# Two-layer graph attention, mixture of experts and a recurrence feature

A Trainium2 kernel in raw Bass, and a series of changes to it. Each change is traced through the code, then its result is given.

The sync queue streams weight halves into the eight slots of `raw`; `raw_in` counts each slot's arrivals, and `used` tells the queue when a slot's matmuls have finished. Tensor multiplies the transposed activations `xT`, and later the attention and expert operands, into the eight PSUM banks of `ps`, while Vector and Scalar copy results out and do the elementwise work. In the expert rounds Scalar and Vector, with GpSimd taking one grain in four, split each weight into a high and a low float32r part, and Tensor multiplies both. Every engine runs its own queue, and all ordering between engines comes from explicit semaphore waits. `xT` is filled twice, once from the first `turn_x` for the first attention layer and once from the second for the gate.

## The inputs

The reference program's inputs, by name, type and shape:

~~~text
x: float32 [128, 768]
src: int32 [4096]
dst: int32 [4096]
L0_gnn_W1: float32 [768, 6144]
L0_gnn_a_src1: float32 [8, 768]
L0_gnn_a_dst1: float32 [8, 768]
L0_gnn_b1: float32 [6144]
L0_gnn_W2: float32 [6144, 768]
L0_gnn_a_src2: float32 [1, 768]
L0_gnn_a_dst2: float32 [1, 768]
L0_gnn_b2: float32 [768]
L0_ffn_Wg: float32 [768, 8]
L0_ffn_bg: float32 [8]
L0_ffn_W1: float32 [8, 768, 3072]
L0_ffn_b1: float32 [8, 3072]
L0_ffn_W2: float32 [8, 3072, 768]
L0_ffn_b2: float32 [8, 768]
L0_ffn_Wv: float32 [768]
L0_ffn_bv: float32 []
L0_ffn_Wm: float32 [768]
L0_ffn_bm: float32 []
L0_ffn_Wo: float32 [2, 768]
L0_ffn_bo: float32 [768]
L0_ffn_bk_scale: float32 []
~~~

## The kernel

This version passes the check below. Parts that the changes do not touch are left out, as marked.

~~~python
import concourse.bass as bass
from concourse import mybir
from contextlib import ExitStack
P = 128
N = 128
D = 768
HEADS = 8
EDGES = 4096
EXPERTS = 8
HID = 3072
KT = D // P
HB = D // 2
QU = HID // D
CAP = 64
ROUNDS = EXPERTS
SLOTS = 8
GRAINS = 4
POOL_GRAIN = 2
VECTOR_GRAINS = (0, 1, 3)
KEEP = 12
EPS = 1e-5
VMAX = 3.0
FCLAMP = 10.0
NEG = -1e30
FAR = 1e18
CL = 8
CH = N // CL
BACK = 32
CP = BACK + CH
CHUNK_SCALE = 2.3 ** -CL
GROUP = 4
SMALL = 10
GNN_HALVES = 2 * 2 * HEADS
ROUND_HALVES = 2 * 2 * QU
EARLY = 3
ATONCE = 6
WARM = (6, 4, 9, 13, 2, 9, 4, 6, 4, 4)
UNITS = [("up", 0), ("up", 1), ("down", 0), ("up", 2), ("down", 1), ("up", 3), ("down", 2), ("down", 3)]
def gnn_moe_kernel(nc, x, src, dst, gw1, gas1, gad1, gb1, gw2, gas2, gad2, gb2,
                   wg, bg, w1, b1, w2, b2, wv, bv, wm, bm, wo, bo, bks, out):
    f32, f32r, bf16, i32 = mybir.dt.float32, mybir.dt.float32r, mybir.dt.bfloat16, mybir.dt.int32
    ALU, ACT = mybir.AluOpType, mybir.ActivationFunctionType
    AX = mybir.AxisListType.X
    V, S, G, T = nc.vector, nc.scalar, nc.gpsimd, nc.tensor
    ctx = ExitStack()
    with ctx:
        ctx.enter_context(nc.allow_non_contiguous_dma(reason="the gate's columns, 768 words each"))
        def sem(name):
            return ctx.enter_context(nc.semaphore(name))
        base = (nc.sbuf_base + 31) // 32 * 32
        ctx.enter_context(nc.sbuf_tensor("slab", [P, (nc.sbuf_usable_end - base - 64) // 4], f32))
        top = [base]
        def size(shape, dt):
            n = 2 if dt == bf16 else 4
            for s in shape[1:]:
                n *= s
            return (n + 31) // 32 * 32
        def place(name, shape, dt=f32):
            t = nc.alloc_sbuf_tensor_at(name, shape, dt, offset=top[0])
            top[0] += size(shape, dt)
            return t
        def region(tenants):
            first, end, got = top[0], top[0], []
            for tensors in tenants:
                top[0] = first
                got += [place(*t) for t in tensors]
                end = max(end, top[0])
            top[0] = end
            return got
        raw = place("raw", [P, SLOTS, 3, D])
        h_sb, whi, wlo = region([
            [("h_sb", [P, HEADS, D])],
            [("whi", [P, GRAINS, 3, HB], f32r), ("wlo", [P, GRAINS, 3, HB], f32r)]])
        (src_hot, dst_hot, early_rows, eluT, gathered, upper, biased, active, hidden,
         y_sb, ffn, place_now, place_T) = region([
             [("src_hot", [P, 8, P], bf16), ("dst_hot", [P, 8, P], bf16), ("early_rows", [1, 3, 2, D])],
             [("eluT", [P, HEADS * KT, P])],
             [("gathered", [P, KT, P], f32r), ("upper", [P, 2, D]), ("biased", [P, KT, CAP]),
              ("active", [P, KT, CAP]), ("hidden", [P, 2, KT, P], f32r), ("y_sb", [P, D]),
              ("ffn", [P, D]), ("place_now", [P, P]), ("place_T", [P, P])]])
        (rows, cf_w, cf_v, cf_t, cf_m, cf_mm, cf_s, cf_x, cf_n, cf_p, cf_b, cf_y, cf_th, cf_q, cf_r, cf_a,
# ... lines 82 to 163 left out
        ps = ctx.enter_context(nc.psum_tensor("ps", [P, 8, 512], f32))
        def col(i, n=1):
            return small[:, i:i + n]
        SUM, MEAN, VAR, RSTD, MX, SS, RS = 0, 1, 2, 3, 4, 12, 20
        TOPP, VSUM, SCORE, VCOL, SMAX, IDX = 28, 29, 30, 32, 33, 34
# ... lines 169 to 208 left out
        def used_in(r, pos):
            return GRAINS * (2 * HEADS + 2 * QU * r + pos)
        def blocks(t):
            return t.rearrange("p (b c) -> p b c", b=2)
        block = ctx.enter_context(nc.Block())
        @block.sync
        def _(sp):
            def gnn_half(n):
                unit, half = n // 2, n % 2
                if unit < HEADS:
                    rows_ = gw1[half * 3 * P:(half + 1) * 3 * P, unit * D:(unit + 1) * D]
                else:
                    at = (unit - HEADS) * D + half * 3 * P
                    rows_ = gw2[at:at + 3 * P, :]
                return rows_.rearrange("(k p) c -> p k c", p=P)
            sp.dma_start(x_sb[:, :], x).then_inc(x_in, 16)
            for n in range(GNN_HALVES):
                if n >= SLOTS:
                    sp.wait_ge(used, 2 * (n - SLOTS + 1))
                sp.dma_start(raw[:, n % SLOTS, :, :], gnn_half(n)).then_inc(raw_in[n % SLOTS], 16)
                if n == 0:
                    for j, vectors in enumerate((gas1, gad1)):
                        sp.dma_start(early_rows[0:1, :, j, :], vectors[0:EARLY, :].unsqueeze(0)).then_inc(early_in, 16)
            def load_round(r, e, first=False):
                for i in range(ROUND_HALVES):
                    kind, q = UNITS[i // 2]
                    half = i % 2
                    if kind == "up":
                        view = w1[e, half * 3 * P:(half + 1) * 3 * P, q * D:(q + 1) * D]
                    else:
                        view = w2[e, q * D + half * 3 * P:q * D + (half + 1) * 3 * P, :]
                    if first and i < SLOTS:
                        sp.wait_ge(used, 2 * (GNN_HALVES + i - SLOTS + 1))
                    elif half == 0:
                        sp.wait_ge(lo_ready, 3 * (2 * QU * r + (i - SLOTS) // 2) + 2)
                    elif first:
                        sp.wait_ge(lo_ready, 3 * ((i - SLOTS) // 2) + 3)
                        sp.wait_ge(lo_pool, (i - SLOTS) // 2 + 1)
                    else:
                        sp.wait_ge(used, used_in(r, (i - SLOTS) // 2 + 1))
                    sp.dma_start(raw[:, i % SLOTS, :, :],
                                 view.rearrange("(k p) c -> p k c", p=P)).then_inc(raw_in[i % SLOTS], 16)
            load_round(0, 0, first=True)
            with sp.Fori(1, ROUNDS) as r:
                load_round(r, r)
            sp.wait_ge(route_ready, 1)
            rounds = sp.value_load(route[0:1, 0:1], min_val=ROUNDS, max_val=ROUNDS + 1)
            expert = sp.value_load(route[0:1, 1:2], min_val=0, max_val=EXPERTS - 1)
            with sp.If(rounds > ROUNDS):
                load_round(ROUNDS, expert)
            sp.end_ifs()
            sp.wait_ge(final_ready, 1)
            sp.dma_start(out, xc[:, :]).then_inc(out_done, 16)
            sp.wait_ge(out_done, 16)
        @block.gpsimd
        def _(pool):
            pairs = [(gas1[h:h + 1, :], gad1[h:h + 1, :]) for h in range(HEADS)]
            pairs += [(gas2, gad2), (gb2, bo), (wo[0:1, :], wo[1:2, :]), (wv, wv)]
            targets = [att2_rows, bias_rows, wo_rows, wv_rows]
            def split_last(r, pos):
                slot = (2 * pos + 1) % SLOTS
                pool.wait_ge(hi_ready, GRAINS * (2 * QU * r + pos) + POOL_GRAIN + 1)
                G.tensor_tensor(wlo[:, POOL_GRAIN, :, :], raw[:, slot, :, 0:HB], whi[:, POOL_GRAIN, :, :].bitcast(f32),
                                ALU.subtract).then_inc(lo_pool, 1)
            G.iota(free_i[:, :], pattern=[[1, P]], base=0, channel_multiplier=0).then_inc(iota_done, 1)
# ... lines 274 to 278 left out
            def fetch(i, landed):
                for j in range(2):
                    pool.dma_start(places[i][:, j, :], pairs[i][j]).then_inc(landed, 16)
# ... lines 282 to 285 left out
            G.tensor_tensor(col(RSTD), col(VAR), half_pow[:, :], ALU.pow).then_inc(rstd_ready, 1)
            pool.wait_ge(early_in, 32)
            for i in range(len(pairs)):
                if i >= EARLY:
                    pool.wait_ge(row_in, 32 * (max(i, HEADS - 1 if i >= ATONCE else ATONCE - 1) - EARLY + 1))
                if 2 <= i < HEADS:
                    pool.wait_ge(alpha_used, i - 1)
# ... lines 293 to 322 left out
            def round_(r, first=0):
                for pos in range(first, 2 * QU):
                    split_last(r, pos)
# ... lines 326 to 333 left out
        def _(act):
            act.dma_start(edges_i[:, 0, :], src.rearrange("(p j) -> p j", p=P)).then_inc(edges_in, 16)
            act.dma_start(edges_i[:, 1, :], dst.rearrange("(p j) -> p j", p=P)).then_inc(edges_in, 16)
            for target, view in (
                    (gb1_rows[:, :], gb1.rearrange("(j p) -> j p", p=P)),
                    (b1_rows[:, 0, :], b1[0:4, :].rearrange("e (j p) -> (e j) p", p=P)),
                    (b1_rows[:, 1, :], b1[4:8, :].rearrange("e (j p) -> (e j) p", p=P)),
                    (b2_sb[:, :], b2),
                    (gate_w[:, :, 0:EXPERTS], wg.rearrange("(k p) e -> p k e", p=P)),
                    (gate_w[:, :, EXPERTS:EXPERTS + 1], wm.rearrange("(k p) e -> p k e", p=P)),
                    (gate_b[:, 0:EXPERTS], bg.to_broadcast([P, EXPERTS])),
                    (gate_b[:, EXPERTS:EXPERTS + 1], bm.to_broadcast([P, 1])),
                    (bv_c[:, :], bv.to_broadcast([P, 1])),
                    (bk_c[:, :], bks.to_broadcast([P, 1]))):
                act.dma_start(target, view).then_inc(small_in, 16)
            def split_high(r, pos, j):
                half, b = j // 2, j % 2
                slot = (2 * pos + half) % SLOTS
                if b == 0:
                    act.wait_ge(raw_in[slot], 16 * (GNN_HALVES // SLOTS + 2 * r + (2 * pos + half) // SLOTS + 1))
                S.copy(whi[:, j, :, :], raw[:, slot, :, b * HB:(b + 1) * HB]).then_inc(hi_ready, 1)
            def take_head(h):
                act.wait_ge(used, GRAINS * (h + 1))
                b = 2 * (h % 2)
                S.activation(blocks(h_sb[:, h, :]), ps[:, b:b + 2, 0:HB], ACT.Identity,
                             scale=col(RSTD)).then_inc(h_ready, 1)
            def exponents(a, n):
                act.wait_ge(att_shift, a + 1)
                S.activation(att_p[:, 0:n, :], att_e[:, 0:n, :], ACT.Exp).then_inc(att_exp, 1)
            def elu_exponent(k):
                act.wait_ge(elu_in, k + 1)
                S.activation(elu_e[:, k % 2, :, :], elu_e[:, k % 2, :, :], ACT.Exp).then_inc(elu_exp, 1)
            act.wait_ge(rstd_ready, 1)
            for h in range(4):
                take_head(h)
            act.wait_ge(bias_done, 1)
            S.copy(gb1_T[:, :], ps[:, 4, 0:HEADS * KT])
            S.copy(b1_T[:, 0:EXPERTS, :].rearrange("p (g e) j -> p g (e j)", g=2),
                   ps[:, 4, 192:384].rearrange("p (g j) -> p g j", g=2)).then_inc(bias_ready, 1)
            take_head(4)
            exponents(0, GROUP)
            take_head(5)
            take_head(6)
            for k in range(4):
                elu_exponent(k)
            take_head(7)
            for k in range(4, 8):
                elu_exponent(k)
            exponents(1, GROUP)
            for k in range(8, 16):
                elu_exponent(k)
            act.wait_ge(alpha_used, HEADS)
            act.wait_ge(agg_done, 2 * HEADS)
            for j in range(GRAINS):
                split_high(0, 0, j)
            act.wait_ge(used, GRAINS * 2 * HEADS)
            S.copy(blocks(h2_sb[:, :]), ps[:, 0:2, 0:HB]).then_inc(h2_ready, 1)
            act.wait_ge(att_shift, 3)
            S.activation(att_p[:, 0, :], att_e[:, 0, :], ACT.Exp, bias=col(MX)).then_inc(att_exp, 1)
            act.wait_ge(xT_done, 4)
            S.copy(xT[:, 3:KT, :].rearrange("p k t -> p (k t)"), ps[:, 6, 0:HB]).then_inc(xT_second, 1)
            act.wait_ge(gate_in, 1)
            S.activation(prob[:, :], prob[:, :], ACT.Exp)
            S.activation(col(SCORE), logit[:, EXPERTS:EXPERTS + 1], ACT.Exp, scale=-1.0).then_inc(gate_exp, 1)
            S.preload_act_table(ACT.Gelu_apprx_tanh)
            act.wait_ge(rank_done, 1)
            act.wait_ge(place_ready, 1)
            S.copy(place_T[:, :], ps[:, 7, 128:256]).then_inc(hot_T_ready, 1)
            def round_(r, first=False):
                def split_highs(pos, grains):
                    for j in grains:
                        act.wait_ge(used, used_in(r, pos - 1) + j + 1)
                        split_high(r, pos, j)
                def take_upper(q):
                    act.wait_ge(used, used_in(r, UNITS.index(("up", q)) + 1))
                    b = 2 * (q % 2)
                    S.copy(blocks(upper[:, q % 2, :]), ps[:, b:b + 2, 0:HB]).then_inc(upper_ready, 1)
                def gelu(q):
                    act.wait_ge(biased_ready, QU * r + q + 1)
                    S.activation(active[:, :, :], biased[:, :, :], ACT.Gelu_apprx_tanh).then_inc(gelu_done, 1)
                for pos, (kind, q) in enumerate(UNITS):
                    if first and pos == 0:
                        continue
# ... lines 417 to 425 left out
                    if first and pos == 1:
                        act.wait_ge(b2_ready, 1)
                        take_y(0)
                    if pos == 2:
                        act.wait_ge(place_turned, r + 1)
                        S.copy(place_T[:, :], ps[:, 5, HB:512]).then_inc(place_T_ready, 1)
            def take_y(n):
                act.wait_ge(used, used_in(n, 0))
                S.copy(blocks(y_sb[:, :]), ps[:, 6:8, 0:HB]).then_inc(y_ready, 1)
            round_(0, first=True)
            act.wait_ge(route_ready, 1)
            rounds = act.value_load(route[0:1, 0:1], min_val=ROUNDS, max_val=ROUNDS + 1)
            with act.Fori(1, rounds) as r:
                round_(r)
            take_y(rounds)
            act.wait_ge(last_dot, 1)
            S.activation(blocks(ffn[:, :]), ps[:, 4:6, 0:HB], ACT.Identity, scale=col(TOPP)).then_inc(last_scaled, 1)
            act.wait_ge(spread, HEADS + 3)
            act.wait_ge(minus_ready, 1)
            S.activation(wo_rows[:, 0, :], wo_rows[:, 0, :], ACT.Identity, scale=bk_c[:, :])
            S.activation(wo_rows[:, 1, :], wo_rows[:, 1, :], ACT.Identity, scale=minus_bk[:, :]).then_inc(wo_scaled, 1)
        @block.vector
        def _(dve):
            steps = [0]
            def step(ins):
                steps[0] += 1
                ins.then_inc(dve_step, 1)
                dve.wait_ge(dve_step, steps[0])
# ... lines 454 to 461 left out
            V.tensor_scalar(e8[:, :], free_f[:, 0:EXPERTS], -float(EXPERTS), None, ALU.add)
            for copy in range(2):
                V.tensor_scalar(slot_no[:, copy, :], free_f[:, 0:CAP], 1.0, None, ALU.add)
            step(V.tensor_scalar(ident[:, :], free_f[:, :], part_f[:, :], None, ALU.is_equal))
            V.tensor_tensor(fold[:, :], ident[:, 0:CAP], ident[:, CAP:2 * CAP], ALU.add).then_inc(consts, 1)
            def normalise(source, i):
                step(V.tensor_scalar(col(MEAN), col(SUM), 1.0 / D, None, ALU.mult))
                V.tensor_scalar(xc[:, :], source[:, :], col(MEAN), None, ALU.subtract).then_inc(xc_ready, 1)
                dve.wait_ge(xc_ready, i)
                step(V.tensor_tensor_reduce(out=xn[:, :], in0=xc[:, :], in1=xc[:, :], scale=1.0, scalar=0.0,
                                            op0=ALU.mult, op1=ALU.add, accum_out=col(SS)))
                V.tensor_scalar(col(VAR), col(SS), 1.0 / D, EPS, ALU.mult, ALU.add).then_inc(var_ready, 1)
            def take_xT(i):
                dve.wait_ge(xT_done, 2 * i - 1)
                V.tensor_copy(xT[:, 0:3, :].rearrange("p k t -> p (k t)"), ps[:, 5, 0:HB]).then_inc(xT_first, 1)
                if i == 1:
                    dve.wait_ge(xT_done, 2)
                    V.tensor_copy(xT[:, 3:KT, :].rearrange("p k t -> p (k t)"), ps[:, 6, 0:HB]).then_inc(xT_first, 1)
            dve.wait_ge(x_in, 16)
            step(V.reduce_sum(col(SUM), x_sb[:, :], AX))
            normalise(x_sb, 1)
            take_xT(1)
            dve.wait_ge(edges_in, 32)
            step(V.tensor_copy(edges_f[:, :, :], edges_i[:, :, :]))
            def hot_edges(c):
                if c:
                    dve.wait_ge(hot_used, c)
                for j, target in ((0, src_hot), (1, dst_hot)):
                    last = V.tensor_tensor(target[:, :, :], free_f[:, :].unsqueeze(1).to_broadcast([P, 8, P]),
                                           edges_f[:, j, 8 * c:8 * c + 8].unsqueeze(2).to_broadcast([P, 8, P]),
                                           ALU.is_equal)
                last.then_inc(hot_ready, 1)
            def take_counts():
                dve.wait_ge(hot_used, 4)
                V.tensor_copy(counts[:, :], ps[:, 7, 0:P])
                step(V.tensor_scalar(mask_bias[:, :], ps[:, 7, 0:P], 0.0, NEG, ALU.is_equal, ALU.mult))
            def head_alpha(h):
                dve.wait_ge(h_ready, h + 1)
                dve.wait_ge(spread, h + 1)
                for j in range(2):
                    dot = V.tensor_tensor_reduce(out=xc[:, :], in0=h_sb[:, h, :], in1=att_rows[:, h % 2, j, :],
                                                 scale=1.0, scalar=0.0, op0=ALU.mult, op1=ALU.add,
                                                 accum_out=alpha[:, j, h:h + 1])
                    if j == 0:
                        step(dot)
                dot.then_inc(alpha_used, 1)
                dve.wait_ge(alpha_used, h + 1)
            def attention(a, n, dst_alpha, turned_at):
                R = ps[:, 4, 0:n * P].rearrange("p (h s) -> p h s", h=n)
                shape = [P, n, P]
                e, p = att_e[:, 0:n, :], att_p[:, 0:n, :]
                dve.wait_ge(att_scores, a + 1)
                step(V.tensor_tensor(p, R, dst_alpha.unsqueeze(2).to_broadcast(shape), ALU.add))
                step(V.scalar_tensor_tensor(out=e, in0=p, scalar=0.2, in1=p, op0=ALU.mult, op1=ALU.max))
                step(V.tensor_tensor(e, e, mask_bias[:, :].unsqueeze(1).to_broadcast(shape), ALU.add))
                step(V.reduce_max(col(MX, n), e, AX))
                V.tensor_tensor(e, e, col(MX, n).unsqueeze(2).to_broadcast(shape), ALU.subtract).then_inc(att_shift, 1)
                dve.wait_ge(att_exp, a + 1)
                step(V.tensor_tensor(p, p, counts[:, :].unsqueeze(1).to_broadcast(shape), ALU.mult))
                step(V.reduce_sum(col(SS, n), p, AX))
                step(V.reciprocal(col(RS, n), col(SS, n)))
                V.tensor_tensor(p, p, col(RS, n).unsqueeze(2).to_broadcast(shape), ALU.mult).then_inc(att_prob, 1)
                dve.wait_ge(att_turned, a + 1)
                V.tensor_copy(att_T[:, 0:n, :].rearrange("p h s -> p (h s)"), turned_at).then_inc(att_ready, 1)
            def split_low(r, pos, j):
                half, b = j // 2, j % 2
                slot = (2 * pos + half) % SLOTS
                dve.wait_ge(hi_ready, GRAINS * (2 * QU * r + pos) + j + 1)
                V.tensor_tensor(wlo[:, j, :, :], raw[:, slot, :, b * HB:(b + 1) * HB],
                                whi[:, j, :, :].bitcast(f32), ALU.subtract).then_inc(lo_ready, 1)
            def elu(k):
                shape = [P, 3, P]
                y, e = elu_y[:, k % 2, :, :], elu_e[:, k % 2, :, :]
                dve.wait_ge(agg_done, k + 1)
                if k >= 2:
                    dve.wait_ge(elu_ready, k - 1)
                step(V.tensor_tensor(y, ps[:, 5 + k % 2, 0:HB].rearrange("p (j t) -> p j t", j=3),
                                     gb1_T[:, 3 * k:3 * k + 3].unsqueeze(2).to_broadcast(shape), ALU.add))
                V.tensor_scalar(e, y, 0.0, None, ALU.min).then_inc(elu_in, 1)
                step(V.tensor_scalar(y, y, 0.0, None, ALU.max))
                if k % 8:
                    elu_out(k - 1)
            def elu_out(k):
                dve.wait_ge(elu_exp, k + 1)
                V.scalar_tensor_tensor(out=eluT[:, 3 * k:3 * k + 3, :], in0=elu_e[:, k % 2, :, :], scalar=-1.0,
                                       in1=elu_y[:, k % 2, :, :], op0=ALU.add, op1=ALU.add).then_inc(elu_ready, 1)
# ... lines 548 to 652 left out
            V.reciprocal(col(TOPP), col(SS))
            def take_gathered(r_done, bank):
                dve.wait_ge(gather_done, r_done)
                view = ps[:, bank, 0:HB].rearrange("p (k j) -> p k j", k=KT)
                V.tensor_copy(gathered[:, :, 0:CAP], view).then_inc(gathered_ready, 1)
                dve.wait_ge(gathered_ready, 2 * r_done - 1)
                V.tensor_tensor(gathered[:, :, CAP:P], view, gathered[:, :, 0:CAP].bitcast(f32),
                                ALU.subtract).then_inc(gathered_ready, 1)
# ... lines 661 to 667 left out
            def take_threshold():
                dve.wait_ge(thr_done, 1)
                V.tensor_scalar(keep[:, :], col(SCORE), ps[:, 4, P:P + 1], None, ALU.is_ge).then_inc(keep_ready, 1)
            def prepare_end():
                dve.wait_ge(small_in, 16 * SMALL)
                dve.wait_ge(keep_ready, 1)
                V.tensor_scalar(minus_bk[:, :], bk_c[:, :], -1.0, None, ALU.mult).then_inc(minus_ready, 1)
                V.tensor_scalar(own_step[:, :], step_mask[:, :], keep[:, :], None, ALU.mult)
                step(V.tensor_tensor_reduce(out=best8[:, :], in0=over[:, :], in1=rank[:, 0:EXPERTS], scale=1.0,
                                            scalar=0.0, op0=ALU.mult, op1=ALU.add, accum_out=rank[:, 8:9]))
                step(V.tensor_scalar(rank[:, 8:9], rank[:, 8:9], -float(CAP), None, ALU.add))
                step(V.tensor_tensor(b1_over[:, :, :], b1_T[:, 0:EXPERTS, :],
                                     over[:, :].unsqueeze(2).to_broadcast([P, EXPERTS, QU * KT]), ALU.mult))
                step(V.reduce_sum(b1_T[:, EXPERTS, :], b1_over[:, :, :].rearrange("p e j -> p j e"), AX))
            def add_ffn(n):
                dve.wait_ge(scattered, n)
                dve.wait_ge(ffn_added, n)
                V.tensor_tensor(blocks(ffn[:, :]), ps[:, 4:6, 0:HB], blocks(ffn[:, :]),
                                ALU.add).then_inc(ffn_added, 1)
            def round_(r, first=False):
                def add_bias(q):
                    dve.wait_ge(turned, QU * r + q + 1)
                    V.tensor_tensor(biased[:, :, :], ps[:, 4, 0:HB].rearrange("p (k j) -> p k j", k=KT),
                                    b1_T[:, bass.ds(r, 1), q * KT:(q + 1) * KT].rearrange("p o k -> p (o k)")
                                    .unsqueeze(2).to_broadcast([P, KT, CAP]),
                                    ALU.add).then_inc(biased_ready, 1)
                def split_hidden(q):
                    dve.wait_ge(gelu_done, QU * r + q + 1)
                    V.tensor_copy(hidden[:, q % 2, :, 0:CAP], active[:, :, :]).then_inc(hidden_ready, 1)
                    dve.wait_ge(hidden_ready, 2 * (QU * r + q) + 1)
                    V.tensor_tensor(hidden[:, q % 2, :, CAP:P], active[:, :, :],
                                    hidden[:, q % 2, :, 0:CAP].bitcast(f32), ALU.subtract).then_inc(hidden_ready, 1)
# ... lines 700 to 770 left out
            step(V.tensor_tensor(cf_p[:, :, :], ps[0:CP, 7, 0:4 * CH].rearrange("p (c m) -> p c m", c=CH),
                                 own_chunk[:, :].unsqueeze(2).to_broadcast([CP, CH, 4]), ALU.mult))
            step(V.reduce_sum(cf_b[:, :], cf_p[:, :, :].rearrange("p c m -> p m c"), AX))
            step(V.tensor_tensor(cf_y[:, :, :, :], cf_w[:, 1:CL + 2, 0:8].rearrange("p s (a b) -> p s a b", a=2),
                                 cf_b[:, :].unsqueeze(1).unsqueeze(1).to_broadcast([CP, CL + 1, 2, 4]), ALU.mult))
            step(V.reduce_sum(cf_th[:, :, :], cf_y[:, :, :, :], AX))
            tx, ty = cf_th[:, 1:CL + 1, :], cf_th[:, 0:CL, :]
# ... lines 778 to 783 left out
            step(V.reciprocal(cf_r[:, :], cf_r[:, :]))
            V.tensor_tensor(cf_a[:, :, :], cf_a[:, :, :], cf_r[:, :].unsqueeze(2).to_broadcast([CP, CL, 2]),
                            ALU.mult).then_inc(cf_ready, 1)
            dve.wait_ge(cf_moved, 3)
# ... lines 788 to 791 left out
            step(V.reciprocal(cf_e[:, :], cf_e[:, :]))
            V.tensor_tensor(cf_g[:, :, :], cf_c[:, :, :], cf_e[:, :].unsqueeze(2).to_broadcast([CH, CL, 2]),
                            ALU.mult).then_inc(cf_ready, 1)
            dve.wait_ge(cf_moved, 4)
            step(V.tensor_tensor(cf_f[:, :, :], ps[:, 7, 0:2 * CL].rearrange("p (j c) -> p j c", j=CL),
                                 own_step[:, :].unsqueeze(2).to_broadcast([P, CL, 2]), ALU.mult))
            step(V.reduce_sum(feats[:, :], cf_f[:, :, :].rearrange("p j c -> p c j"), AX))
            step(V.tensor_scalar(feats[:, :], feats[:, :], FCLAMP, -FCLAMP, ALU.min, ALU.max))
            dve.wait_ge(x1_done, 1)
            dve.wait_ge(wo_scaled, 1)
            step(V.scalar_tensor_tensor(out=x1[:, :], in0=wo_rows[:, 0, :], scalar=feats[:, 0:1], in1=x1[:, :],
                                        op0=ALU.mult, op1=ALU.add))
            V.scalar_tensor_tensor(out=xc[:, :], in0=wo_rows[:, 1, :], scalar=feats[:, 1:2], in1=x1[:, :],
                                   op0=ALU.mult, op1=ALU.add).then_inc(final_ready, 1)
        @block.tensor
        def _(pe):
            def turn_x(i):
                pe.wait_ge(xc_ready, i)
                for half in range(2):
                    for k in range(3):
                        c = (3 * half + k) * P
                        last = T.transpose(ps[:, 5 + half, k * P:(k + 1) * P], xc[:, c:c + P], ident[:, :])
                    last.then_inc(xT_done, 1)
            def stay_warm(n, bank=7):
                for _ in range(n):
                    T.matmul(ps[:, bank, 0:P], ident[:, :], ident[:, :], start=True, stop=True)
            pe.wait_ge(consts, 1)
            stay_warm(WARM[0])
            turn_x(1)
            stay_warm(WARM[1])
            def raw_ready(n):
                pe.wait_ge(raw_in[n % SLOTS], 16 * (n // SLOTS + 1))
            def head_up(h, halves=(0, 1)):
                if h >= 2 and 0 in halves:
                    pe.wait_ge(h_ready, h - 1)
                for half in halves:
                    n = 2 * h + half
                    raw_ready(n)
                    if n == 1:
                        pe.wait_ge(xT_first, 2)
                    for k in range(3):
                        for b in range(2):
                            last = T.matmul(ps[:, 2 * (h % 2) + b, 0:HB], xT[:, 3 * half + k, :],
                                            raw[:, n % SLOTS, k, b * HB:(b + 1) * HB],
                                            start=(n % 2 == 0 and k == 0), stop=(n % 2 == 1 and k == 2))
                    last.then_inc(used, 2)
            def scores(a, n, source):
                if a:
                    pe.wait_ge(att_ready, a)
                for h in range(n):
                    last = T.matmul(ps[:, 4, h * P:(h + 1) * P], source(h).to_broadcast([P, P]), ident[:, :],
                                    start=True, stop=True)
                last.then_inc(att_scores, 1)
            def turn_weights(a, n, first):
                pe.wait_ge(att_prob, a + 1)
                for h in range(n):
                    last = T.transpose(ps[:, 4, first + h * P:first + (h + 1) * P], att_p[:, h, :], ident[:, :])
                last.then_inc(att_turned, 1)
            def aggregate(k):
                h = k // 2
                pe.wait_ge(att_ready, h // GROUP + 1)
                if k >= 2:
                    pe.wait_ge(elu_in, k - 1)
                for j in range(3):
                    c = (3 * (k % 2) + j) * P
                    last = T.matmul(ps[:, 5 + k % 2, j * P:(j + 1) * P], h_sb[:, h, c:c + P],
                                    att_T[:, h % GROUP, :], start=True, stop=True)
                last.then_inc(agg_done, 1)
            def head_down(h, halves=(0, 1)):
                for half in halves:
                    pe.wait_ge(elu_ready, 2 * h + half + 1)
                    n = 2 * (HEADS + h) + half
                    raw_ready(n)
                    for k in range(3):
                        for b in range(2):
                            last = T.matmul(ps[:, b, 0:HB], eluT[:, KT * h + 3 * half + k, :],
                                            raw[:, n % SLOTS, k, b * HB:(b + 1) * HB],
                                            start=(h == 0 and half == 0 and k == 0),
                                            stop=(h == HEADS - 1 and half == 1 and k == 2))
                    last.then_inc(used, 2)
            def turn_biases():
                pe.wait_ge(small_in, 16 * SMALL)
                T.transpose(ps[:, 4, 0:HEADS * KT], gb1_rows[:, :], ident[0:HEADS * KT, 0:HEADS * KT])
                for g in range(2):
                    last = T.transpose(ps[:, 4, 192 + 96 * g:288 + 96 * g], b1_rows[:, g, :], ident[0:96, 0:96])
                last.then_inc(bias_done, 1)
            def count_edges(c):
                pe.wait_ge(hot_ready, c + 1)
                for j in range(8):
                    last = T.matmul(ps[:, 7, 0:P], dst_hot[:, j, :], src_hot[:, j, :],
                                    start=(c == 0 and j == 0), stop=False)
                if c == 3:
                    last = T.matmul(ps[:, 7, 0:P], ident_b[:, :], ident_b[:, :], start=False, stop=True)
                last.then_inc(hot_used, 1)
            pe.wait_ge(xT_first, 1)
            for h in range(4):
                head_up(h)
# ... lines 889 to 918 left out
            head_down(2, [1])
            aggregate(8)
            aggregate(9)
            head_down(3, [0])
            aggregate(10)
            aggregate(11)
            head_down(3, [1])
            aggregate(12)
            aggregate(13)
            head_down(4, [0])
            aggregate(14)
            aggregate(15)
            head_down(4, [1])
            for h in range(5, HEADS):
                head_down(h)
            stay_warm(WARM[2])
            pe.wait_ge(alpha_used, HEADS + 1)
            scores(2, 1, lambda h: alpha2[:, 0, :])
            stay_warm(WARM[3])
            turn_weights(2, 1, P)
            stay_warm(WARM[4])
            pe.wait_ge(att_ready, 3)
            pe.wait_ge(h2_ready, 1)
            for b in range(2):
                last = T.matmul(ps[:, 2 + b, 0:HB], att_T[:, 0, :], h2_sb[:, b * HB:(b + 1) * HB],
                                start=True, stop=True)
            last.then_inc(out2_done, 1)
            stay_warm(WARM[5], 0)
            turn_x(2)
            stay_warm(WARM[6], 0)
            pe.wait_ge(xT_first, 3)
            for k in range(KT):
                if k == 3:
                    pe.wait_ge(xT_second, 1)
                last = T.matmul(ps[:, 7, 0:EXPERTS + 1], xT[:, k, :], gate_w[:, k, :], start=(k == 0),
                                stop=(k == KT - 1))
            last.then_inc(logit_done, 1)
            stay_warm(WARM[7], 0)
            pe.wait_ge(onehot_ready, 1)
            T.matmul(ps[:, 7, 16:24], later[:, :], hot, start=True, stop=True)
            T.matmul(ps[:, 7, 24:32], ones[:, :], hot, start=True, stop=True)
            T.transpose(ps[:, 7, 128:256], hot_wide[:, :], ident[:, :]).then_inc(rank_done, 1)
            stay_warm(WARM[8], 0)
            def gather(bank):
                for k in range(KT):
                    last = T.matmul(ps[:, bank, k * CAP:(k + 1) * CAP], xn[:, k * P:(k + 1) * P],
                                    place_now[:, 0:CAP], start=True, stop=True)
                last.then_inc(gather_done, 1)
            pe.wait_ge(xn_ready, 1)
            pe.wait_ge(place_ready, 1)
            gather(5)
            pe.wait_ge(score_ready, 1)
            T.matmul(ps[0:1, 4, 0:P], col(SCORE), ident[:, :], start=True, stop=True).then_inc(score_turned, 1)
            stay_warm(WARM[9], 0)
            def threshold():
                pe.wait_ge(thr_ready, 1)
                T.matmul(ps[:, 4, P:P + 1], ones[0:1, :], top16[0:1, KEEP - 1:KEEP], start=True,
                         stop=True).then_inc(thr_done, 1)
            def first_y():
                pe.wait_ge(hot_T_ready, 1)
                for b in range(2):
                    last = T.matmul(ps[:, 6 + b, 0:HB], ident[0:EXPERTS, :], b2_sb[:, b * HB:(b + 1) * HB],
                                    start=True, stop=True)
                last.then_inc(b2_ready, 1)
            def round_(r, first=False):
                unit0 = 2 * QU * r
                def stream(pos, stationary, bank, first, last_, grains=range(GRAINS)):
                    for j in grains:
                        half, b = j // 2, j % 2
# ... lines 988 to 991 left out
                        for k in range(3):
                            for part in (whi, wlo):
                                last = T.matmul(ps[:, bank + b, 0:HB], stationary[:, 3 * half + k, :],
                                                part[:, j, k, :],
                                                start=(first and half == 0 and k == 0 and part is whi),
                                                stop=(last_ and half == 1 and k == 2 and part is wlo))
                        last.then_inc(used, 1)
                def turn_upper(q):
                    pe.wait_ge(upper_ready, QU * r + q + 1)
                    for k in range(KT):
                        last = T.matmul(ps[:, 4, k * CAP:(k + 1) * CAP], upper[:, q % 2, k * P:(k + 1) * P],
                                        fold[:, :], start=True, stop=True)
                    last.then_inc(turned, 1)
                def up(q, grains):
                    stream(UNITS.index(("up", q)), gathered, 2 * (q % 2), True, True, grains)
                def down(q, grains):
                    if 0 in grains:
                        pe.wait_ge(hidden_ready, 2 * (QU * r + q + 1))
                    stream(UNITS.index(("down", q)), hidden[:, q % 2, :, :], 6, q == 0, q == QU - 1, grains)
# ... lines 1011 to 1024 left out
                pe.wait_ge(ffn_added, r + 2)
                T.transpose(ps[:, 5, HB:512], place_now[:, :], ident[:, :]).then_inc(place_turned, 1)
                turn_upper(0)
                up(1, range(3 if first else 1, GRAINS))
# ... lines 1029 to 1043 left out
            def scatter(n):
                pe.wait_ge(y_ready, n + 1)
                for b in range(2):
                    last = T.matmul(ps[:, 4 + b, 0:HB], place_T[:, :], y_sb[:, b * HB:(b + 1) * HB],
                                    start=True, stop=True)
                last.then_inc(scattered, 1)
# ... lines 1050 to 1057 left out
            T.matmul(ps[0:CP, 7, 0:CL], to_forward[:, :], v_steps[:, :], start=True, stop=False)
            T.matmul(ps[0:CP, 7, 0:CL], to_back[:, :], v_steps[:, ::-1], start=False, stop=True).then_inc(v_turned, 1)
            pe.wait_ge(cf_ready, 1)
            T.matmul(ps[0:2, 7, 0:16 * CH], direction[:, :], cf_m[:, :, :].rearrange("p c m -> p (c m)"),
                     start=True, stop=True).then_inc(cf_moved, 1)
            pe.wait_ge(cf_ready, 2)
            T.matmul(ps[0:CP, 7, 0:4 * CH], to_chunks[:, :], cf_s[:, :, :].rearrange("p c m -> p (c m)"),
                     start=True, stop=True).then_inc(cf_moved, 1)
            pe.wait_ge(cf_ready, 3)
            T.matmul(ps[0:CH, 7, 0:2 * CL], ident[0:CP, 0:CH], cf_a[:, :, :].rearrange("p j c -> p (j c)"),
                     start=True, stop=False)
            T.matmul(ps[0:CH, 7, 0:2 * CL].rearrange("p (j c) -> p j c", j=CL), turn_back[:, :],
                     cf_a[:, ::-1, :], start=False, stop=True).then_inc(cf_moved, 1)
            pe.wait_ge(cf_ready, 4)
            T.matmul(ps[:, 7, 0:2 * CL], to_nodes[:, :], cf_g[:, :, :].rearrange("p j c -> p (j c)"),
                     start=True, stop=True).then_inc(cf_moved, 1)
_SHAPES = {
    "x": (N, D), "src": (EDGES,), "dst": (EDGES,), "L0_gnn_W1": (D, HEADS * D), "L0_gnn_a_src1": (HEADS, D),
# ... lines 1076 to 1082 left out
def kernel(**inputs):
# ... lines 1084 to 1089 left out
    for name, shape in _SHAPES.items():
        a = _np.ascontiguousarray(inputs[name]).reshape(shape)
        arrays[f"in_{name}"] = a
        args.append(nc.dram_tensor(f"in_{name}", shape, _mybir.dt.from_np(a.dtype), kind="ExternalInput").ap())
    out = nc.dram_tensor("out", (N, D), _mybir.dt.float32, kind="ExternalOutput").ap()
# ... lines 1095 to 1098 left out
~~~

## The check

Each version is built for the chip and then run in the instruction-level simulator with its race detector on. The run must end, and the outputs must be finite and agree with the reference within bounds. A version can fail by a data race (a PSUM bank conflict among them), a semaphore race, a deadlock, NaN or inf, wrong values, a read of memory that it has not written, or a refusal by the build. The simulator fills memory that was never written with NaN and refuses most reads of bytes that still belong to an earlier tile.

## Change 1, to the kernel above

This one passes the check and is taken as given; a later change starts from it.

~~~diff
--- before.py
+++ after.py
@@ -222,13 +222,12 @@
                     rows_ = gw2[at:at + 3 * P, :]
                 return rows_.rearrange("(k p) c -> p k c", p=P)
             sp.dma_start(x_sb[:, :], x).then_inc(x_in, 16)
+            for j, vectors in enumerate((gas1, gad1)):
+                sp.dma_start(early_rows[0:1, :, j, :], vectors[0:EARLY, :].unsqueeze(0)).then_inc(early_in, 16)
             for n in range(GNN_HALVES):
                 if n >= SLOTS:
                     sp.wait_ge(used, 2 * (n - SLOTS + 1))
                 sp.dma_start(raw[:, n % SLOTS, :, :], gnn_half(n)).then_inc(raw_in[n % SLOTS], 16)
-                if n == 0:
-                    for j, vectors in enumerate((gas1, gad1)):
-                        sp.dma_start(early_rows[0:1, :, j, :], vectors[0:EARLY, :].unsqueeze(0)).then_inc(early_in, 16)
             def load_round(r, e, first=False):
                 for i in range(ROUND_HALVES):
                     kind, q = UNITS[i // 2]
~~~

## Change 2, on top of change 1

~~~diff
--- before.py
+++ after.py
@@ -34,7 +34,6 @@
 ROUND_HALVES = 2 * 2 * QU
 EARLY = 3
 ATONCE = 6
-WARM = (6, 4, 9, 13, 2, 9, 4, 6, 4, 4)
 UNITS = [("up", 0), ("up", 1), ("down", 0), ("up", 2), ("down", 1), ("up", 3), ("down", 2), ("down", 3)]
 def gnn_moe_kernel(nc, x, src, dst, gw1, gas1, gad1, gb1, gw2, gas2, gad2, gb2,
                    wg, bg, w1, b1, w2, b2, wv, bv, wm, bm, wo, bo, bks, out):
@@ -345,6 +344,9 @@
                     (bv_c[:, :], bv.to_broadcast([P, 1])),
                     (bk_c[:, :], bks.to_broadcast([P, 1]))):
                 act.dma_start(target, view).then_inc(small_in, 16)
+            def take_xT(i):
+                act.wait_ge(xT_done, 2 * i)
+                S.copy(xT[:, 3:KT, :].rearrange("p k t -> p (k t)"), ps[:, 6, 0:HB]).then_inc(xT_second, 1)
             def split_high(r, pos, j):
                 half, b = j // 2, j % 2
                 slot = (2 * pos + half) % SLOTS
@@ -362,6 +364,7 @@
             def elu_exponent(k):
                 act.wait_ge(elu_in, k + 1)
                 S.activation(elu_e[:, k % 2, :, :], elu_e[:, k % 2, :, :], ACT.Exp).then_inc(elu_exp, 1)
+            take_xT(1)
             act.wait_ge(rstd_ready, 1)
             for h in range(4):
                 take_head(h)
@@ -389,8 +392,7 @@
             S.copy(blocks(h2_sb[:, :]), ps[:, 0:2, 0:HB]).then_inc(h2_ready, 1)
             act.wait_ge(att_shift, 3)
             S.activation(att_p[:, 0, :], att_e[:, 0, :], ACT.Exp, bias=col(MX)).then_inc(att_exp, 1)
-            act.wait_ge(xT_done, 4)
-            S.copy(xT[:, 3:KT, :].rearrange("p k t -> p (k t)"), ps[:, 6, 0:HB]).then_inc(xT_second, 1)
+            take_xT(2)
             act.wait_ge(gate_in, 1)
             S.activation(prob[:, :], prob[:, :], ACT.Exp)
             S.activation(col(SCORE), logit[:, EXPERTS:EXPERTS + 1], ACT.Exp, scale=-1.0).then_inc(gate_exp, 1)
@@ -473,9 +475,6 @@
             def take_xT(i):
                 dve.wait_ge(xT_done, 2 * i - 1)
                 V.tensor_copy(xT[:, 0:3, :].rearrange("p k t -> p (k t)"), ps[:, 5, 0:HB]).then_inc(xT_first, 1)
-                if i == 1:
-                    dve.wait_ge(xT_done, 2)
-                    V.tensor_copy(xT[:, 3:KT, :].rearrange("p k t -> p (k t)"), ps[:, 6, 0:HB]).then_inc(xT_first, 1)
             dve.wait_ge(x_in, 16)
             step(V.reduce_sum(col(SUM), x_sb[:, :], AX))
             normalise(x_sb, 1)
@@ -811,13 +810,8 @@
                         c = (3 * half + k) * P
                         last = T.transpose(ps[:, 5 + half, k * P:(k + 1) * P], xc[:, c:c + P], ident[:, :])
                     last.then_inc(xT_done, 1)
-            def stay_warm(n, bank=7):
-                for _ in range(n):
-                    T.matmul(ps[:, bank, 0:P], ident[:, :], ident[:, :], start=True, stop=True)
             pe.wait_ge(consts, 1)
-            stay_warm(WARM[0])
             turn_x(1)
-            stay_warm(WARM[1])
             def raw_ready(n):
                 pe.wait_ge(raw_in[n % SLOTS], 16 * (n // SLOTS + 1))
             def head_up(h, halves=(0, 1)):
@@ -827,7 +821,7 @@
                     n = 2 * h + half
                     raw_ready(n)
                     if n == 1:
-                        pe.wait_ge(xT_first, 2)
+                        pe.wait_ge(xT_second, 1)
                     for k in range(3):
                         for b in range(2):
                             last = T.matmul(ps[:, 2 * (h % 2) + b, 0:HB], xT[:, 3 * half + k, :],
@@ -930,34 +924,27 @@
             head_down(4, [1])
             for h in range(5, HEADS):
                 head_down(h)
-            stay_warm(WARM[2])
             pe.wait_ge(alpha_used, HEADS + 1)
             scores(2, 1, lambda h: alpha2[:, 0, :])
-            stay_warm(WARM[3])
             turn_weights(2, 1, P)
-            stay_warm(WARM[4])
             pe.wait_ge(att_ready, 3)
             pe.wait_ge(h2_ready, 1)
             for b in range(2):
                 last = T.matmul(ps[:, 2 + b, 0:HB], att_T[:, 0, :], h2_sb[:, b * HB:(b + 1) * HB],
                                 start=True, stop=True)
             last.then_inc(out2_done, 1)
-            stay_warm(WARM[5], 0)
             turn_x(2)
-            stay_warm(WARM[6], 0)
-            pe.wait_ge(xT_first, 3)
+            pe.wait_ge(xT_first, 2)
             for k in range(KT):
                 if k == 3:
-                    pe.wait_ge(xT_second, 1)
+                    pe.wait_ge(xT_second, 2)
                 last = T.matmul(ps[:, 7, 0:EXPERTS + 1], xT[:, k, :], gate_w[:, k, :], start=(k == 0),
                                 stop=(k == KT - 1))
             last.then_inc(logit_done, 1)
-            stay_warm(WARM[7], 0)
             pe.wait_ge(onehot_ready, 1)
             T.matmul(ps[:, 7, 16:24], later[:, :], hot, start=True, stop=True)
             T.matmul(ps[:, 7, 24:32], ones[:, :], hot, start=True, stop=True)
             T.transpose(ps[:, 7, 128:256], hot_wide[:, :], ident[:, :]).then_inc(rank_done, 1)
-            stay_warm(WARM[8], 0)
             def gather(bank):
                 for k in range(KT):
                     last = T.matmul(ps[:, bank, k * CAP:(k + 1) * CAP], xn[:, k * P:(k + 1) * P],
@@ -968,7 +955,6 @@
             gather(5)
             pe.wait_ge(score_ready, 1)
             T.matmul(ps[0:1, 4, 0:P], col(SCORE), ident[:, :], start=True, stop=True).then_inc(score_turned, 1)
-            stay_warm(WARM[9], 0)
             def threshold():
                 pe.wait_ge(thr_ready, 1)
                 T.matmul(ps[:, 4, P:P + 1], ones[0:1, :], top16[0:1, KEEP - 1:KEEP], start=True,
~~~

The change moves the first pass's copy of `xT[:, 3:KT, :]` from Vector to Scalar, renumbers the `xT_first` and `xT_second` waits, and removes `WARM` and every `stay_warm` matmul shown. Two things are to be checked: whether each renumbered wait is met only by the `xT` copy it guards, and whether `take_xT(1)` on Scalar can finish without needing work queued behind it.

Vector's `take_xT` now adds 1 to `xT_first` per call, so the first pass gives 1 and the second 2. Scalar's `take_xT(1)` waits for `xT_done` at 2 and brings `xT_second` to 1; `take_xT(2)` waits for 4 and brings it to 2. `turn_x` adds 2 per call, so counts 3 and 4 come from `turn_x(2)`. Half 1 of head 0 reads behind `xT_second` at 1, which also puts the copy's read of bank 6 before `aggregate(1)` writes there. The gate reads blocks 0 to 2 behind `xT_first` at 2 and blocks 3 to 5 behind `xT_second` at 2.

Ahead of `take_xT(1)` Scalar's queue holds only DMA starts. Tensor reaches `turn_x(1)` through `consts` and `xc_ready`. In the version it starts from, Scalar's first compute, `take_head(0)`, already waited for `used` at 4, hence for head 0's half 1 and for `xT_done` at 2. Nothing leading to that count needs Scalar work queued behind. The removed `stay_warm` matmuls carry no wait and no increment.

Verdict: it passes the check.

Result: the version passed the check.

## Change 3, to the kernel above

~~~diff
--- before.py
+++ after.py
@@ -943,17 +943,14 @@
                 last = T.matmul(ps[:, 2 + b, 0:HB], att_T[:, 0, :], h2_sb[:, b * HB:(b + 1) * HB],
                                 start=True, stop=True)
             last.then_inc(out2_done, 1)
-            stay_warm(WARM[5], 0)
             turn_x(2)
-            stay_warm(WARM[6], 0)
-            pe.wait_ge(xT_first, 3)
+            pe.wait_ge(xT_first, 2)
             for k in range(KT):
                 if k == 3:
-                    pe.wait_ge(xT_second, 1)
+                    pe.wait_ge(xT_second, 2)
                 last = T.matmul(ps[:, 7, 0:EXPERTS + 1], xT[:, k, :], gate_w[:, k, :], start=(k == 0),
                                 stop=(k == KT - 1))
             last.then_inc(logit_done, 1)
-            stay_warm(WARM[7], 0)
             pe.wait_ge(onehot_ready, 1)
             T.matmul(ps[:, 7, 16:24], later[:, :], hot, start=True, stop=True)
             T.matmul(ps[:, 7, 24:32], ones[:, :], hot, start=True, stop=True)
~~~

The change removes three `stay_warm` calls around `turn_x(2)` and the gate matmuls, and makes those matmuls wait for `xT_first` at 2 and `xT_second` at 2. Two things are to be checked: whether `xT_first` at 2 implies that the second pass's copy into `xT[:, 0:3, :]` is done, and whether the increments of `xT_second` before that wait add up to 2.

Vector's `take_xT(1)` increments `xT_first` twice, once after the bank 5 copy and once in its `if i == 1` branch after the bank 6 copy. The count is 2 before head 0's half 1 starts, since that half waits for `pe.wait_ge(xT_first, 2)`. Vector's `take_xT(2)` raises it to 3. So the gate's wait for 2 is already met when Tensor reaches it. Inside `take_xT`, the second-pass copy into `xT[:, 0:3, :]` waits only for `xT_done` at 3, the end of the first half of `turn_x(2)`. That places it after those transposes, not after the gate matmuls issued behind them. The matmuls with `k` from 0 to 2 read `xT[:, 0:3, :]` while Vector may be writing it: a data race that can feed first-pass values to the gate.

The printed `S.copy` behind `act.wait_ge(xT_done, 4)` adds 1 to `xT_second`, outside any loop. The wait for 2 stays short by one, and Tensor would stop at `k == 3`. The unguarded reads at `k` 0 to 2 stand ahead of that wait, so the race is met first.

Verdict: it fails with a data race.

Result: the version failed with a data race.

~~~text
RaceCondition: Single-core race (core 0)
WRITE(xT_96) without proper synchronization with prior op READ(xT_96) which is PE instruction #343, but this WRITE is only synchronized with PE instructions through #339.
Prior Instruction I-2495 :  PE Matmult wait:S[xT_first]>=2 out=[dt.float32@ps_set+3584:[[4096, 128], [1, 9]]] in=[dt.float32@gate_w_123_set:[[54, 128], [1, 9]], dt.float32@xT_96_set:[[768, 128], [1, 128]]] start_tensor_calc=True stop_tensor_calc=False tile_size=(128, 128) tile_position=(0, 0) 
Current Instruction I-1502 : DVE TensorCopy wait:S[xT_done]>=3 out=[dt.float32@xT_96_set:[[768, 128], [1, 384]]] in=[dt.float32@ps_set+2560:[[4096, 128], [1, 384]]]  update:S[xT_first]++1
~~~

## Change 4, to the kernel above

~~~diff
--- before.py
+++ after.py
@@ -931,29 +931,23 @@
             head_down(4, [1])
             for h in range(5, HEADS):
                 head_down(h)
-            stay_warm(WARM[2])
             pe.wait_ge(alpha_used, HEADS + 1)
             scores(2, 1, lambda h: alpha2[:, 0, :])
-            stay_warm(WARM[3])
             turn_weights(2, 1, P)
-            stay_warm(WARM[4])
             pe.wait_ge(att_ready, 3)
             pe.wait_ge(h2_ready, 1)
             for b in range(2):
                 last = T.matmul(ps[:, 2 + b, 0:HB], att_T[:, 0, :], h2_sb[:, b * HB:(b + 1) * HB],
                                 start=True, stop=True)
             last.then_inc(out2_done, 1)
-            stay_warm(WARM[5], 0)
             turn_x(2)
-            stay_warm(WARM[6], 0)
-            pe.wait_ge(xT_first, 3)
+            pe.wait_ge(xT_first, 2)
             for k in range(KT):
                 if k == 3:
-                    pe.wait_ge(xT_second, 1)
+                    pe.wait_ge(xT_second, 2)
                 last = T.matmul(ps[:, 7, 0:EXPERTS + 1], xT[:, k, :], gate_w[:, k, :], start=(k == 0),
                                 stop=(k == KT - 1))
             last.then_inc(logit_done, 1)
-            stay_warm(WARM[7], 0)
             pe.wait_ge(onehot_ready, 1)
             T.matmul(ps[:, 7, 16:24], later[:, :], hot, start=True, stop=True)
             T.matmul(ps[:, 7, 24:32], ones[:, :], hot, start=True, stop=True)
~~~

The change removes six `stay_warm` calls between the last `head_down` and the routing matmuls, and sets the gate matmuls' waits to `xT_first` at 2 and `xT_second` at 2. Two things are to be checked: whether `xT_second` receives two increments that do not depend on the waiting matmuls, and whether `xT_first` at 2 is reached only once `xT[:, 0:3, :]` holds the second pass's values.

`xT_second` is incremented by one printed line, Scalar's `S.copy(xT[:, 3:KT, :]...)` behind `act.wait_ge(xT_done, 4)`, which runs once and gives 1. Later on its queue Scalar meets `act.wait_ge(rank_done, 1)`, and Tensor raises `rank_done` only after the gate matmuls. The wait for 2 at `k == 3` is thus one increment short and would stall Tensor. Three gate matmuls, `k` 0 to 2, are issued before that wait.

Those three are guarded by `pe.wait_ge(xT_first, 2)`. In the first pass Vector's `take_xT(1)` adds 1 for bank 5 and 1 more under `if i == 1`, so the count stands at 2 from the start of head 0's half 1. The second-pass copy supplies the third increment, and no wait here asks for it. That copy is released by `xT_done` at 3, after the first three transposes of `turn_x(2)`, and no printed wait holds it behind the gate matmuls. Vector writes `xT[:, 0:3, :]` while Tensor may still be reading it. This race is reached ahead of the stall.

Verdict: it fails with a data race.

Result: the version failed with a data race.

~~~text
RaceCondition: Single-core race (core 0)
WRITE(xT_96) without proper synchronization with prior op READ(xT_96) which is PE instruction #319, but this WRITE is only synchronized with PE instructions through #315.
Prior Instruction I-2471 :  PE Matmult wait:S[xT_first]>=2 out=[dt.float32@ps_set+3584:[[4096, 128], [1, 9]]] in=[dt.float32@gate_w_123_set:[[54, 128], [1, 9]], dt.float32@xT_96_set:[[768, 128], [1, 128]]] start_tensor_calc=True stop_tensor_calc=False tile_size=(128, 128) tile_position=(0, 0) 
Current Instruction I-1502 : DVE TensorCopy wait:S[xT_done]>=3 out=[dt.float32@xT_96_set:[[768, 128], [1, 384]]] in=[dt.float32@ps_set+2560:[[4096, 128], [1, 384]]]  update:S[xT_first]++1
~~~
